# A change to a kernel

A Trainium2 kernel in raw Bass. Each change is traced through the code before it is run; then its result is given, and at the end why.

## The inputs

The reference program's inputs, by name, type and shape:

~~~text
x: float32 [6250, 256]
src: int32 [100000]
dst: int32 [100000]
edge_weight1: float32 [100000, 1]
L0_gnn_mW1: float32 [513, 256]
L0_gnn_mb1: float32 [256]
L0_gnn_ln_g: float32 [256]
L0_gnn_ln_b: float32 [256]
L0_gnn_mW2: float32 [256, 256]
L0_gnn_mb2: float32 [256]
L0_gnn_uW1: float32 [512, 256]
L0_gnn_ub1: float32 [256]
L0_gnn_uW2: float32 [256, 256]
L0_gnn_ub2: float32 [256]
L0_ffn_router_w: float32 [8, 256]
L0_ffn_w1: float32 [8, 256, 256]
L0_ffn_b1: float32 [8, 256]
L0_ffn_w2: float32 [8, 256, 256]
L0_ffn_b2: float32 [8, 256]
~~~

## The kernel

This version passes the check below. Parts that the changes do not touch are left out, as marked.

~~~python
from contextlib import ExitStack
import numpy as np
import concourse.bass as bass
from concourse import mybir
from concourse.alu_op_type import AluOpType as ALU
f32, bf16, i32 = mybir.dt.float32, mybir.dt.bfloat16, mybir.dt.int32
i16 = mybir.dt.int16
ACT = mybir.ActivationFunctionType
AX = mybir.AxisListType
P = 128
N, D, E, X = 6250, 256, 100000, 8
KC = D // P
NB = 125
BK = N // NB
EC = E // NB
CQ = 4
CF = 2 * CQ
GC = 50
NG = EC // GC
SB = 10
NS = GC // SB
GQ = (GC * NB + BK * (CQ - 1)) // CQ
KQ = -(-GQ // P)
LO = CQ * KQ
BX = BK + 1
CT = P // CQ
G = ((E + NG * BK * (CQ - 1)) // CQ + BK * (CT - 1)) // CT
PAIRS = -(-G // 2)
TB = 4
TAILS = -(-PAIRS // TB)
TR = 2 * TB
TP = TAILS
CH = G * CT
SPARE = KQ * P
TABP = -(-G // P)
LD = 11
PADT = 32
PADD = 16 + 2 * LD
MAGIC = float(0x5f3759df)
MSG = 14592
WORK = 17616
EPS = 1e-5
# ... lines 43 to 45 left out
PARTS = [slice(0, 80), slice(80, NB)]
TPARTS = [slice(0, 96), slice(96, TP)]
CB = 2
NC = GC // CB
RI = 4
RG = 4
AC = 10
NP2 = BK // 2
# ... lines 54 to 58 left out
class Step:
    def __init__(self, it, unroll, c):
        self.it, self.unroll, self.c = it, unroll, c
# ... lines 62 to 65 left out
    def of(self, scale=1, add=0):
        const = scale * self.c + add
        return const if isinstance(self.it, int) else self.it * (scale * self.unroll) + const
    def per(self, d, scale=1, add=0):
        const = scale * (self.c // d) + add
        return const if isinstance(self.it, int) else self.it * (scale * self.unroll // d) + const
    def mod(self, k):
        return self.c % k
    def within(self, n):
        return not isinstance(self.it, int) or 0 <= self.c < n
def pipeline(eng, n, depth, unroll, step, enter=None, peel=1):
    first = max(peel, -(-depth // unroll))
    last = (n - 1) // unroll
# ... lines 79 to 93 left out
def wait(eng, sem, value):
    if isinstance(value, int) and value <= 0:
        return
    eng.wait_ge(sem, value)
# ... lines 98 to 101 left out
def gnn_moe_kernel(nc, x, src, dst, edge_w, mW1, mb1, ln_g, ln_b, mW2, mb2, uW1, ub1, uW2, ub2,
                   router_w, w1, b1, w2, b2, out):
    ctx = ExitStack()
    with ctx:
        def sb(name, shape, dt=f32):
            return ctx.enter_context(nc.sbuf_tensor(name, shape, dt))
        def sem(name):
            return ctx.enter_context(nc.semaphore(name))
        ctx.enter_context(nc.allow_non_contiguous_dma(reason="small vectors laid along partitions"))
        recd = nc.dram_tensor("edge_records", (CH + NG * SPARE, CF), f32).ap()
        dstd = nc.dram_tensor("dst_half", (N, D), f32).ap()
        wcd = nc.dram_tensor("edge_weight_column", (3, D), bf16).ap()
        xsd = nc.dram_tensor("routed_tokens", (XT * P, XW), f32).ap()
        yd = nc.dram_tensor("expert_rows", (K2 * N + XD * P, D), f32).ap()
        xtabd = nc.dram_tensor("tile_experts", (P, 1), i32).ap()
# ... lines 117 to 124 stand in the diff
        W2c = sb("W2c", [P, KC, D])
        b2c = sb("b2c", [P, D])
        ub2b = sb("ub2b", [P, D])
        mv1 = sb("mv1", [P, BK, 2])
        ident = sb("ident", [P, P])
# ... lines 130 to 133 left out
        stage = sb("stage", [P, RG, KQ * CF])
        ps = ctx.enter_context(nc.psum_tensor("ps", [P, 8, 512], f32))
        at = [0]
        def cut(floats, shape=None, dt=f32, restart=False, **dims):
            if restart:
                at[0] = 0
            a = work[:, at[0]:at[0] + floats]
            at[0] += floats
            assert at[0] <= WORK
            a = a if dt == f32 else a.bitcast(dt)
            return a.rearrange(shape, **dims) if shape else a
# ... lines 145 to 154 left out
        at[0] = 0
        nch, lc, before, delta, step_of, lcp, fresh = [chunks() for _ in range(7)]
# ... lines 157 to 163 left out
        at[0] = 0
        hi1 = cut(RI * SB * P, "p (r c n) -> p r c n", r=RI, c=SB)
        lov = cut(RI * SB * 2 * LO, "p (r c n f) -> p r c n f", r=RI, c=SB, n=LO)
        assert at[0] == ring_end
        lo1 = cut(2 * SB * LO // 2, "p (r c n) -> p r c n", dt=bf16, r=2, c=SB)
        prod = cut(2 * GC // NS * BK, "p (r c b) -> p r c b", r=2, c=SB)
        val = cut(EC * 2, "p (c f) -> p c f", f=2)
        onesf = cut(P)
        onesh = cut(P // 2, dt=bf16)
# ... lines 173 to 177 left out
        ntile = cut(BK)
        ntilei = cut(BK, dt=i32)
# ... lines 180 to 192 stand in the diff
        at[0] = -(-max(at[0], MSG) // 16) * 16
        tabrow = work[0:1, at[0]:at[0] + PADT + P * TABP].bitcast(i32)
        tabdve = work[0:1, at[0] + PADT + P * TABP:at[0] + PADT + PADD + 2 * P * TABP].bitcast(i32)
        small = [cut(GC, dt=i32) for _ in range(4)]
# ... lines 197 to 217 stand in the diff
        recl = ring[0:TP, 0:2 * TF]
        relt = ring[0:TP, 2 * TF:3 * TF]
        dstt = ring[0:TP, 3 * TF:4 * TF]
# ... lines 221 to 231 left out
        x_in = sem("x_in")
        w_in = sem("w_in")
# ... lines 234 to 238 left out
        rk = sem("vector_chain")
# ... lines 240 to 245 left out
        blk_ready = sem("blk_ready")
        blk_out = sem("blk_out")
        blk_in = sem("blk_in")
        home_ready = sem("chunk_homes")
        rank_ps = sem("positions_summed")
        rank_taken = sem("positions_taken")
        lov_ready = sem("sort_operands")
        sorted_ps = sem("columns_sorted")
        staged = sem("chunks_staged")
        stat_mean = sem("row_means")
        stat_sq = sem("row_spreads")
        scat = [sem(f"scattered{i}") for i in range(RG)]
        scat_done = sem("scat_done")
        recl_in = sem("records_in")
# ... lines 260 to 262 left out
        cols_tr = sem("columns_turned")
        rel_copied = sem("rel_copied")
# ... lines 265 to 287 stand in the diff
                sp.dma_start(srci[e], src.rearrange("(p c) -> p c", p=NB)).then_inc(src_in, 16)
                sp.dma_start(dsti[e], dst.rearrange("(p c) -> p c", p=NB)).then_inc(edges_in, 16)
# ... lines 290 to 297 left out
                for t in range(0, BK, 10):
                    for p in PARTS:
                        sp.dma_start(agg[p, t:t + 10, :], xv[p, t:t + 10, :]).then_inc(x_in, 16)
                for h in range(2):
                    sp.dma_start(W1ab[:, :, h * D:(h + 1) * D],
                                 mW1[h * D:(h + 1) * D, :].rearrange("(k p) n -> p k n", p=P)).then_inc(w_in, 16)
                sp.dma_start(mb1b, mb1.partition_broadcast(P)).then_inc(w_in, 16)
                sp.dma_start(b2c[:, :], mb2.partition_broadcast(P)).then_inc(w_in, 16)
                sp.dma_start(ub2b[:, :], ub2.partition_broadcast(P)).then_inc(w_in, 16)
                sp.dma_start(lng, ln_g.rearrange("(k p) -> p k", p=P)).then_inc(w_in, 16)
                sp.dma_start(lnb, ln_b.rearrange("(k p) -> p k", p=P)).then_inc(w_in, 16)
                sp.dma_start(w1c[0:1], mW1[2 * D:2 * D + 1, :]).then_inc(w_in, 16)
                sp.dma_start(uW1h, uW1[0:D, :].rearrange("(k p) n -> p k n", p=P)).then_inc(u_in, 16)
                sp.wait_ge(wcol_ready, 1)
# ... lines 312 to 353 stand in the diff
            def _(pool):
                nc.gpsimd.memset(rec[:, :, :], 0.0).then_inc(zeros_set, 1)
# ... lines 356 to 358 left out
                nc.gpsimd.memset(ident[:, :], 0.0).then_inc(consts, 1)
                nc.gpsimd.memset(onesh, 1.0).then_inc(consts, 1)
# ... lines 361 to 372 left out
                nc.gpsimd.affine_select(out=ident[:, :], in_=ident[:, :], compare_op=ALU.not_equal, fill=1.0,
                                        base=0, pattern=[[-1, P]], channel_multiplier=1).then_inc(consts, 1)
# ... lines 375 to 380 stand in the diff
                    i = g % RG
                    pool.wait_ge(staged, g + 1)
                    for k in range(KQ):
                        nc.gpsimd.indirect_dma_start(
                            recd, bass.IndirectOffsetOnAxis(ap=home[:, g, k:k + 1], axis=0),
# ... lines 386 to 391 stand in the diff
            @block.vector
            def _(dve):
                done = [0]
                def link(ins):
                    done[0] += 1
                    ins.then_inc(rk, 1)
                    dve.wait_ge(rk, done[0])
# ... lines 399 to 442 left out
                v.tensor_tensor(tt[64:65], lc[64:65, :, 0:BK], step_of[64:65, :, 0:BK], ALU.subtract).then_inc(lc_ready, 1)
# ... lines 444 to 451 left out
                link(v.tensor_tensor_scan(start, onesf[:, 0:BK], ntile, 0.0, ALU.mult, ALU.add))
                link(v.tensor_tensor(start, start, ntile, ALU.subtract))
                ge = cmp.rearrange("p (k b) -> p k b", k=TABP)
# ... lines 455 to 461 stand in the diff
                link(v.tensor_copy(delta[:, :, BK], spare))
                link(v.tensor_copy(step_of[:, :, 0], delta[:, :, 0]))
                link(v.tensor_tensor(step_of[:, :, 1:BX], delta[:, :, 1:BX], delta[:, :, 0:BK], ALU.subtract))
# ... lines 465 to 473 left out
                made = [0]
                def positions(g):
                    dve.wait_ge(rank_ps, g + 1)
                    for s in range(NS + 1):
                        if s < NS:
                            v.tensor_tensor(prod[e, s % 2], one_hot(g)[e, s * SB:(s + 1) * SB, :],
                                            ps[e, s, 0:SB * BK].rearrange("p (c b) -> p c b", c=SB),
                                            ALU.mult).then_inc(rank_taken, 1)
# ... lines 482 to 492 left out
                def operands(g, s):
                    m = g * NS + s
                    r = m % RI
                    wait(dve, sorted_ps, m - RI + 1)
                    wait(dve, lov_ready, m - 1)
                    cols = slice(s * SB, (s + 1) * SB)
                    v.tensor_tensor(lo1[e, m % 2], lof[e, cols].unsqueeze(2).to_broadcast([NB, SB, LO]),
                                    iota_f[e, 0:LO].unsqueeze(1).to_broadcast([NB, SB, LO]), ALU.is_equal).then_inc(rk, 1)
# ... lines 501 to 504 left out
                    done[0] += 1
                    dve.wait_ge(rk, one)
# ... lines 507 to 539 stand in the diff
                                    ALU.mult).then_inc(w2g_ready, 1)
                    v.tensor_scalar(lnbb[:, k], onesf, lnb[:, k:k + 1], None, ALU.mult).then_inc(w2g_ready, 1)
                dve.wait_ge(w2m_ready, 1)
                for k in range(KC):
# ... lines 544 to 551 stand in the diff
                link(v.tensor_scalar(relt.bitcast(i32), packi, 13, None, ALU.arith_shift_right))
                link(v.tensor_scalar(packi, packi, (1 << 13) - 1, None, ALU.bitwise_and))
# ... lines 554 to 562 left out
                link(v.tensor_tensor(wres, wres, rowf[:, 2], ALU.subtract))
                v.tensor_copy(rowf[:, 3], wres).then_inc(rows_ready, 1)
                dve.wait_ge(cols_tr, 2)
# ... lines 566 to 593 stand in the diff
                    act.wait_ge(tt_ps, NG // 2 * (h + 1))
                    nc.scalar.activation(tt[0:NC, NG // 2 * h:NG // 2 * (h + 1), :],
                                         ps[0:NC, 6 + h, 0:NG // 2 * BK].rearrange("p (g b) -> p g b", b=BK),
                                         ACT.Copy).then_inc(tt_ready, 1)
                def mean(t):
                    nc.scalar.activation(ps[e, 7, 0:D], agg[e, t, :], ACT.Copy, scale=-1.0 / D,
                                         accum_out=negm[e, t:t + 1]).then_inc(stat_mean, 1)
                def spread(t):
                    act.wait_ge(stat_mean, t + 1)
# ... lines 603 to 646 stand in the diff
                def position_sums(g):
                    wait(pe, rank_taken, g * NS)
# ... lines 649 to 672 left out
                for h in range(2):
                    pe.wait_ge(tt_ready, h + 1)
# ... lines 675 to 695 stand in the diff
                for k in range(KC):
# ... lines 697 to 702 stand in the diff
                        last = t_.transpose(ps[:, 2 * q + k // 4, k % 4 * TP:(k % 4 + 1) * TP], cols[:, k * P:(k + 1) * P],
# ... lines 704 to 736 stand in the diff
        NEWTON = 3
# ... lines 738 to 752 left out
        tmp = cut(NB8 * 2, "p (r u) -> p r u", r=NB8)
        def messages():
            n_pairs, n_tails = PAIRS, TAILS
            own = []
            def sem(name):
                own.append(nc.alloc_semaphore(name=name))
                return own[-1]
# ... lines 760 to 774 left out
            with nc.Block() as block:
                @block.sync
                def _(sp):
                    def step(m):
                        r = m.mod(RO)
                        wait(sp, pe_steps, m.of(TB, TB - RO * TB))
                        cols = bass.ds(m.of(2 * TB * P), 2 * TB * P)
                        sp.dma_start(ohT[0:NB, r], srcd[0, cols].partition_broadcast(NB)).then_inc(rows_in[r], 16)
                        sp.dma_start(ohT[NB:P, r], wtd[:, cols]).then_inc(rows_in[r], 16)
# ... lines 784 to 795 left out
                    def step(m):
                        if m.within(n_pairs):
                            gather(m)
                    pipeline(pool, n_pairs, 0, RB, step, peel=2)
                @block.vector
                def _(dve):
# ... lines 802 to 807 left out
                    regs = [v.alloc_register(f"block_of_tile{j}") for j in range(16)]
                    offs = [None] * 16
# ... lines 810 to 814 left out
                    def norm(b, k, last):
# ... lines 816 to 823 left out
                        if k == 0:
                            ins = v.scalar_tensor_tensor(out=tmp, in0=ssum[:, now], scalar=1.0 / D ** 2, in1=ssum[:, now],
                                                         op0=ALU.mult, op1=ALU.mult)
                        elif k == 1:
                            ins = v.scalar_tensor_tensor(out=var, in0=ssq[:, now], scalar=1.0 / D, in1=tmp,
                                                         op0=ALU.mult, op1=ALU.subtract)
                        elif k == 2:
                            ins = v.tensor_scalar(var, var, 0.0, EPS, ALU.max, ALU.add)
# ... lines 832 to 839 left out
                        elif t == 1:
                            ins = v.tensor_tensor(tmp, tmp, hvar, ALU.mult)
                        else:
                            ins = v.scalar_tensor_tensor(out=y, in0=tmp, scalar=1.5, in1=y, op0=ALU.add, op1=ALU.mult)
# ... lines 844 to 903 left out
                def _(act):
                    def step(m):
# ... lines 906 to 919 left out
                        if a.within(n_pairs):
                            act.wait_ge(pre_sb, a.of(1, 1))
                            wait(act, nrm, a.per(NB8, LINKS, -LINKS))
# ... lines 923 to 932 left out
                def _(pe):
# ... lines 934 to 944 stand in the diff
                            if m.mod(TB) == 0:
                                pe.wait_ge(ohT_ready, m.per(TB, 1, 1))
                            wait(pe, pre_sb, m.of(1, -1))
                            for u in range(2):
                                o = offs[2 * m.mod(8) + u]
# ... lines 950 to 956 stand in the diff
                            pe.wait_ge(sT_ready, a.of(1, 1))
# ... lines 958 to 980 left out
                    pipeline(pe, n_pairs, LG, 8, step, enter, peel=2)
# ... lines 982 to 988 stand in the diff
            wat[0] += floats
# ... lines 990 to 1015 left out
        cut(0, restart=True)
# ... lines 1017 to 1077 left out
                def step(m):
                    a = m - UA
                    if a.within(NP2):
                        wait(sp, y1b_ready, a.of(1, -1))
                        sp.dma_start(un[a.mod(2)], ud[bass.ds(a.of(), 1)].rearrange("t p k u n -> (t p) k (u n)")).then_inc(un_in[a.mod(2)], 16)
                    s = m.mod(RP)
                    if m.within(NP2):
                        wait(sp, xh_ready, m.of(1, 1 - RP))
                        rows = x[bass.ds(m.of(2 * NB), 2 * NB), :].rearrange("(u p) f -> p u f", p=NB)
                        for p in PARTS:
                            sp.dma_start(xp[s][p], rows[p]).then_inc(xp_in[s], 16)
                        empty_slots(m)
# ... lines 1090 to 1108 left out
                def step(m):
                    a = m - U2
                    if a.within(NP2):
                        pool.wait_ge(var3_ready, a.of(1, 1))
                        nc.gpsimd.tensor_tensor(mv3[n_, bass.ds(a.of(2), 2), 1], var3[a.mod(2)][n_], half3[n_], ALU.pow).then_inc(rstd3_ready, 1)
# ... lines 1114 to 1262 left out
        cut(0, restart=True)
# ... lines 1264 to 1314 left out
                def link(ins):
                    done[0] += 1
                    ins.then_inc(tk, 1)
                    dve.wait_ge(tk, done[0])
# ... lines 1319 to 1379 left out
        RX, RY, RS = 8, 4, 4
        L1, L2H, L2 = 1, 2, 3
        cut(0, restart=True)
# ... lines 1383 to 1389 left out
        hT = cut(2 * 2 * D, "p (r n) -> p r n", r=2)
# ... lines 1391 to 1414 left out
                def step(m):
                    r = m.mod(RX)
                    wait(sp, y_out[m.mod(RY)], m.per(RY, 32, -32))
                    sp.dma_start(xs[:, r], xsd[bass.ds(m.of(2 * P), 2 * P), :].rearrange("(u p) w -> p u w", p=P)).then_inc(xs_in[r], 16)
# ... lines 1419 to 1428 left out
                def step(m):
                    y = m - L2
                    if y.within(XP):
                        r = y.mod(RY)
                        wait_apart(pool, yb_ready, y.of(1, 1), passed_pool)
                        for u in range(2):
                            pool.indirect_dma_start(yd, bass.IndirectOffsetOnAxis(ap=xsr[:, y.mod(RX), u, D:XW], axis=0),
                                                    yb[:, r, u], None).then_inc(y_out[r], 16)
# ... lines 1437 to 1484 left out
                def step(m):
                    if m.within(XP):
                        act.wait_ge(xs_tr, m.of(1, 1))
                        wait(act, h_ps, m.of(1, -1))
                        nc.scalar.activation(xsT[:, m.mod(2)], ps[:, 0, :], ACT.Copy).then_inc(xsT_ready, 1)
                    a = m - L1
                    if a.within(XP):
                        act.wait_ge(hb_ready, a.of(1, 1))
                        wait(act, h_tr, a.of(1, -1))
                        nc.scalar.activation(hg[:, a.mod(2)], hb, ACT.Gelu).then_inc(hg_ready, 1)
                    a = m - L2H
                    if a.within(XP):
                        act.wait_ge(h_tr, a.of(1, 1))
                        wait(act, y_ps, a.of(1, -1))
                        nc.scalar.activation(hT[:, a.mod(2)], ps[:, 2, :], ACT.Copy).then_inc(hT_ready, 1)
# ... lines 1500 to 1554 left out
        cut(0, restart=True)
# ... lines 1556 to 1563 left out
                def step(m):
                    r = m.mod(RF)
                    wait(sp, acc_add, m.of(4, 4 - 4 * RF))
                    rows = yd[bass.ds(m.of(2 * NB * K2), 2 * NB * K2), :]
                    byrow = rows.rearrange("(u p k) n -> p u k n", p=NB, k=K2)
                    for p in PARTS:
                        sp.dma_start(yin[p, r], byrow[p]).then_inc(yin_in[r], 16)
# ... lines 1571 to 1573 left out
                def step(m):
                    r = m.mod(RF)
                    act.wait_ge(acc_add, m.of(4, 4))
                    rows = out[bass.ds(m.of(2 * NB), 2 * NB), :].rearrange("(u p) f -> p u f", p=NB)
                    for p in PARTS:
                        act.dma_start(rows[p], acc[p, r]).then_inc(o_out[r], 16)
# ... lines 1580 to 1585 left out
                def step(m):
                    r = m.mod(RF)
                    dve.wait_ge(yin_in[r], m.per(RF, 32, 32))
                    wait(dve, o_out[r], m.per(RF, 32, 0))
                    for k in range(K2):
                        for u in range(2):
                            t = bass.ds(m.of(2, u), 1)
                            if k:
                                dve.wait_ge(acc_add, m.of(4, u + 1))
                            before = acc[n_, r, u] if k else agg[n_, t, :].rearrange("p t f -> p (t f)")
                            v.scalar_tensor_tensor(out=acc[n_, r, u], in0=yin[n_, r, u, k], scalar=(m1, m2)[k][n_, t],
                                                   in1=before, op0=ALU.mult, op1=ALU.add).then_inc(acc_add, 1)
# ... lines 1598 to 1614 left out
~~~

## The check

Each version is built for the chip and then run in the instruction-level simulator with its race detector on. The run must end, and the outputs must be finite and agree with the reference within bounds. A version can fail by a data race, a semaphore race, a deadlock, NaN or inf, wrong values, a read of memory that it has not written, or a refusal by the build. The simulator fills memory that was never written with NaN and refuses most reads of bytes that still belong to an earlier tile.

## Change 1, to the kernel above

~~~diff
--- before.py
+++ after.py
@@ -117,8 +117,8 @@
         ud = nc.dram_tensor("update_node_half", (NP2, P, KC, 2, NB), f32).ap()
         srcd = nc.dram_tensor("tile_sources", (1, G * P), bf16).ap()
         wtd = nc.dram_tensor("tile_weights", (3, G * P), bf16).ap()
-        tabd = nc.dram_tensor("tile_blocks", (P, TABP), i32).ap()
-        ablk = sb("ablk", [P, 3, BK * D], bf16)
+        tabd = nc.dram_tensor("tile_blocks", (2, P, TABP), i32).ap()
+        ablk = sb("ablk", [P, BK, 3, D], bf16)
         agg = sb("agg", [P, BK, D])
         rec = sb("rec", [P, G, 2])
         work = sb("work", [P, WORK])
@@ -180,13 +180,17 @@
         start = cut(BK)
         gidx = cut(TABP)
         tblk = cut(TABP)
-        tblki = cut(TABP, dt=i32)
+        tblki = cut(2 * TABP, "p (h k) -> p h k", dt=i32, h=2)
         W1ab = cut(KC * 2 * D, "p (k n) -> p k n", k=KC)
         mb1b = cut(D)
+        atmp = mb1b
         lng = cut(KC)
         lnb = cut(KC)
+        late = at[0]
         w1c = cut(D)
         wcp = cut(3 * D // 2, "p (k n) -> p k n", dt=bf16, k=3)
+        uout = work[:, late:late + KC * 2 * NB].rearrange("p (k u n) -> p k u n", k=KC, u=2)
+        mbp = cut(D // 2, dt=bf16)
         uW1h = cut(KC * D, "p (k n) -> p k n", k=KC)
         negm = cut(BK)
         sqs = cut(BK)
@@ -197,21 +201,15 @@
         spot = [cut(GC) for _ in range(3)]
         tt = cut(NG * BK // 2, "p (g b) -> p g b", dt=bf16, g=NG)
         home = cut(NG * KQ, "p (g k) -> p g k", dt=i32, g=NG)
-        ohb = ablk[:, :, :].rearrange("p k n -> p (k n)")
+        ohb = ablk[:, :, :, :].rearrange("p b k n -> p (b k n)")
         ohl = rec[:, :, :].rearrange("p g f -> p (g f)").bitcast(bf16)
         def one_hot(g):
             flat = ohb[:, g * GC * BK:(g + 1) * GC * BK] if g < NG - 1 else ohl[:, 0:GC * BK]
             return flat.rearrange("p (c b) -> p c b", c=GC)
-        vals = val.rearrange("p c f -> p (c f)")
-        hn = [vals[:, 0:D], vals[:, D:2 * D]]
-        bout = [vals[:, 2 * D:3 * D], vals[:, 3 * D:4 * D]]
-        atmp = [vals[:, 4 * D:5 * D], vals[:, 5 * D:6 * D]]
         prods = prod.rearrange("p r c b -> p (r c b)")
-        hnT = [prods[:, 0:KC * NB].rearrange("p (k n) -> p k n", k=KC),
-               prods[:, KC * NB:2 * KC * NB].rearrange("p (k n) -> p k n", k=KC)]
-        uout = [prods[:, (2 + k) * KC * NB:(3 + k) * KC * NB].rearrange("p (f n) -> p f n", f=KC) for k in range(2)]
         tri = prods[:, 0:P]
         los = lo1.rearrange("p r c n -> p (r c n)").bitcast(f32)
+        part = lo1.rearrange("p r c n -> p (r c n)")[:, 0:D]
         lnbb = los[:, 0:KC * P].rearrange("p (k n) -> p k n", k=KC)
         TF = TR * P
         ring = work[:, 0:ring_end]
@@ -265,23 +263,28 @@
         dst_copied = sem("dst_copied")
         var_ready = sem("var_ready")
         std_ready = sem("std_ready")
-        nd = sem("node_chain")
         wcol_ready = sem("wcol_ready")
         wcol_out = sem("wcol_out")
         wcol_in = sem("wcol_in")
         w2g_ready = sem("w2g_ready")
         w2m_ready = sem("w2m_ready")
+        bias_set = sem("bias_set")
+        bias_ready = sem("bias_parts")
+        hn_coef = sem("hn_coefficients")
         hn_ready = sem("hn_ready")
         hn_tr = sem("hn_tr")
         hnT_ready = sem("hnT_ready")
         ab_ready = sem("ab_ready")
-        b_copied = sem("b_copied")
+        b_copied = sem("ab_copied")
+        c2_ready = sem("second_part")
+        c3_ready = sem("third_part")
         a_taken = sem("a_taken")
-        b_stored = [sem("b_stored0"), sem("b_stored1")]
+        b_stored = sem("b_stored")
         u_in = sem("u_in")
         u_ps = sem("u_ps")
         u_copied = sem("u_copied")
-        u_stored = [sem("u_stored0"), sem("u_stored1")]
+        u_stored = sem("u_stored")
+        LATE = BK - NG * NS // 2
         with nc.Block() as block:
             @block.sync
             def _(sp):
@@ -312,42 +315,39 @@
                 sp.dma_start(wcd.rearrange("k n -> (k n)").rearrange("(a n) -> a n", a=1),
                              wcp[0:1].rearrange("p k n -> p (k n)")).then_inc(wcol_out, 16)
                 sp.wait_ge(wcol_out, 16)
-                for k in range(3):
-                    row = wcd[k, :].partition_broadcast(BK).partition_broadcast(P - NB)
-                    sp.dma_start(ablk[NB:P, k, :].rearrange("p (b n) -> p b n", b=BK), row).then_inc(wcol_in, 16)
-                sp.wait_ge(blk_ready, 1)
-                sp.dma_start(tabd, tblki).then_inc(blk_out, 16)
+                row = wcd.rearrange("k n -> (k n)").partition_broadcast(BK).partition_broadcast(P - NB)
+                sp.dma_start(ablk[NB:P, :, :, :].rearrange("p b k n -> p b (k n)"), row).then_inc(wcol_in, 16)
+                sp.wait_ge(blk_ready, 2)
+                sp.dma_start(tabd.rearrange("h p k -> p h k"), tblki).then_inc(blk_out, 16)
+                def stores(t):
+                    sp.wait_ge(b_copied, 2 * (t + 1))
+                    for p in PARTS:
+                        sp.dma_start(dstd[t * NB + p.start:t * NB + p.stop, :], agg[p, t, :]).then_inc(b_stored, 16)
+                    if t % 2:
+                        sp.wait_ge(u_copied, t + 1)
+                        sp.dma_start(ud[t // 2].rearrange("p k u n -> p (k u n)"),
+                                     uout.rearrange("p k u n -> p (k u n)")).then_inc(u_stored, 16)
+                for t in range(BK - LATE):
+                    stores(t)
                 sp.wait_ge(sorted_ps, EC // SB)
                 sp.dma_start(W2raw.rearrange("p (k n) -> p k n", k=KC),
                              mW2.rearrange("(k p) n -> p k n", p=P)).then_inc(w2_in, 16)
+                for t in range(BK - LATE, BK):
+                    stores(t)
                 sp.wait_ge(scat_done, 1)
-                for p in TPARTS:
-                    sp.dma_start(recl[p], recd[0:CH, :].rearrange("(t r) f -> t (r f)", t=TP)[p]).then_inc(recl_in, 16)
                 sp.wait_ge(blk_out, 16)
                 sp.wait_ge(pads_set, 2)
-                tabline = tabd.rearrange("p k -> (p k)").rearrange("(a n) -> a n", a=1)
-                sp.dma_start(tabrow[:, PADT:PADT + P * TABP], tabline).then_inc(blk_in, 16)
-                sp.dma_start(tabdve[:, PADD:PADD + P * TABP], tabline).then_inc(blk_in, 16)
+                tabline = tabd.rearrange("h p k -> h (p k)")
+                sp.dma_start(tabrow[:, PADT:PADT + P * TABP], tabline[0:1]).then_inc(blk_in, 16)
+                sp.dma_start(tabdve[:, PADD:PADD + P * TABP], tabline[1:2]).then_inc(blk_in, 16)
                 for k in range(4):
                     sp.wait_ge(rows_ready, k + 1)
                     line = srcd if k == 0 else wtd[k - 1:k, :]
                     for p in TPARTS:
                         sp.dma_start(line.rearrange("a (t n) -> (a t) n", t=TP)[p], rowf[p, k]).then_inc(rows_out, 16)
-                def step(m):
-                    sp.wait_ge(b_copied, m.of(1, 1))
-                    for p in PARTS:
-                        sp.dma_start(dstd[bass.ds(m.of(NB, p.start), p.stop - p.start), :],
-                                     bout[m.mod(2)][p]).then_inc(b_stored[m.mod(2)], 16)
-                    sp.wait_ge(u_copied, m.of(1, 1))
-                    sp.dma_start(ud[bass.ds(m.per(2), 1), :, :, m.mod(2), :].rearrange("t p f n -> (t p) f n"),
-                                 uout[m.mod(2)]).then_inc(u_stored[m.mod(2)], 16)
-                with sp.Fori(0, BK // 2) as it:
-                    for c in range(2):
-                        step(Step(it, 2, c))
-                for h in range(2):
-                    sp.wait_ge(b_stored[h], 32 * (BK // 2))
-                    sp.wait_ge(u_stored[h], 16 * (BK // 2))
-                sp.wait_ge(wcol_in, 48)
+                sp.wait_ge(b_stored, 32 * BK)
+                sp.wait_ge(u_stored, 16 * NP2)
+                sp.wait_ge(wcol_in, 16)
                 sp.wait_ge(blk_in, 32)
                 sp.wait_ge(rows_out, 128)
             @block.gpsimd
@@ -375,6 +375,26 @@
                 nc.gpsimd.affine_select(out=tri, in_=onesf, compare_op=ALU.is_gt, fill=0.0,
                                         base=0, pattern=[[1, P]], channel_multiplier=-1).then_inc(consts, 1)
                 nc.gpsimd.memset(pick[:, NC - 1:NC], 1.0).then_inc(consts, 1)
+                made = [0]
+                def after(ins):
+                    made[0] += 1
+                    ins.then_inc(bias_set, 1)
+                    pool.wait_ge(bias_set, made[0])
+                pool.wait_ge(w_in, 16 * 8)
+                o, h = slice(0, 1), slice(0, 65)
+                after(nc.gpsimd.tensor_copy(wcp[o, 0], w1c[o]))
+                after(nc.gpsimd.tensor_tensor(w1c[o], w1c[o], wcp[o, 0], ALU.subtract))
+                after(nc.gpsimd.tensor_copy(wcp[o, 1], w1c[o]))
+                after(nc.gpsimd.tensor_tensor(w1c[o], w1c[o], wcp[o, 1], ALU.subtract))
+                nc.gpsimd.tensor_copy(wcp[o, 2], w1c[o]).then_inc(wcol_ready, 1)
+                after(nc.gpsimd.memset(mbp[h], 0.0))
+                for k in range(3):
+                    row = slice(32 * k, 32 * k + 1)
+                    after(nc.gpsimd.tensor_copy(part[h], mb1b[h]))
+                    nc.gpsimd.tensor_copy(mbp[row], part[row]).then_inc(bias_ready, 1)
+                    pool.wait_ge(bias_ready, k + 1)
+                    if k < 2:
+                        after(nc.gpsimd.tensor_tensor(mb1b[h], mb1b[h], part[h], ALU.subtract))
                 pool.wait_ge(home_ready, 1)
                 pool.wait_ge(zeros_out, 64)
                 for g in range(NG):
@@ -386,6 +406,8 @@
                             stage[:, i, k * CF:(k + 1) * CF], None).then_inc(scat[i], 16)
                 for i in range(RG):
                     pool.wait_ge(scat[i], 16 * KQ * (NG // RG))
+                for p in TPARTS:
+                    nc.gpsimd.dma_start(recl[p], recd[0:CH, :].rearrange("(t r) f -> t (r f)", t=TP)[p]).then_inc(recl_in, 16)
                 pool.sem_inc(scat_done, 1)
                 nc.gpsimd.memset(tabrow[:, 0:PADT], 0).then_inc(pads_set, 1)
                 nc.gpsimd.memset(tabdve[:, 0:PADD], 0).then_inc(pads_set, 1)
@@ -455,7 +477,8 @@
                 link(v.tensor_tensor(ge, start.unsqueeze(1).to_broadcast([P, TABP, BK]),
                                      gidx.unsqueeze(2).to_broadcast([P, TABP, BK]), ALU.is_le))
                 link(v.tensor_reduce(out=tblk, in_=ge, axis=AX.X, op=ALU.add))
-                v.tensor_scalar(tblki, tblk, -1.0, float(D), ALU.add, ALU.mult).then_inc(blk_ready, 1)
+                v.tensor_scalar(tblki[:, 0], tblk, -1.0, float(3 * D), ALU.add, ALU.mult).then_inc(blk_ready, 1)
+                v.tensor_scalar(tblki[:, 1], tblk, -1.0, float(D), ALU.add, ALU.mult).then_inc(blk_ready, 1)
                 link(v.tensor_tensor(delta, before, lc, ALU.subtract))
                 link(v.tensor_scalar(start, start, float(CT), None, ALU.mult))
                 link(v.tensor_tensor(delta[:, :, 0:BK], delta[:, :, 0:BK], start.unsqueeze(1).to_broadcast([P, NG, BK]), ALU.add))
@@ -507,33 +530,46 @@
                     v.tensor_tensor(lov[e, r], lo1[e, m % 2].unsqueeze(3).to_broadcast([NB, SB, LO, 2]),
                                     val[e, g * GC + s * SB:g * GC + (s + 1) * SB, :].unsqueeze(2).to_broadcast([NB, SB, LO, 2]),
                                     ALU.mult).then_inc(lov_ready, 1)
-                dve.wait_ge(w_in, 16 * 8)
-                o = slice(0, 1)
-                link(v.tensor_copy(wcp[o, 0], w1c[o]))
-                link(v.tensor_tensor(w1c[o], w1c[o], wcp[o, 0], ALU.subtract))
-                link(v.tensor_copy(wcp[o, 1], w1c[o]))
-                link(v.tensor_tensor(w1c[o], w1c[o], wcp[o, 1], ALU.subtract))
-                v.tensor_copy(wcp[o, 2], w1c[o]).then_inc(wcol_ready, 1)
+                def second(t):
+                    dve.wait_ge(b_copied, 2 * (t + 1))
+                    v.tensor_tensor(atmp[e], ps[e, 6, 0:D], ablk[e, t, 0], ALU.subtract).then_inc(a_taken, 1)
+                def third(t):
+                    dve.wait_ge(c2_ready, t + 1)
+                    v.tensor_tensor(ablk[e, t, 2], atmp[e], ablk[e, t, 1], ALU.subtract).then_inc(c3_ready, 1)
+                def node_parts(m):
+                    if m % 2 == 1 and m >= 3:
+                        t = (m - 3) // 2
+                        if t > 0:
+                            third(t - 1)
+                        second(t)
+                dve.wait_ge(stat_sq, BK)
+                link(v.tensor_scalar(mv1[e, :, 0], negm[e], -1.0, None, ALU.mult))
+                link(v.tensor_scalar(mv1[e, :, 1], sqs[e], 1.0 / D, None, ALU.mult))
+                v.tensor_scalar(mv1[e, :, 1], mv1[e, :, 1], EPS, None, ALU.add).then_inc(var_ready, 1)
                 positions(0)
+                dve.wait_ge(std_ready, 1)
+                link(v.reciprocal(mv1[e, :, 1], mv1[e, :, 1]))
+                v.tensor_tensor(sqs[e], negm[e], mv1[e, :, 1], ALU.mult).then_inc(hn_coef, 1)
                 split_a()
                 split_b()
                 for g in range(NG):
                     for s in range(NS - 2):
                         operands(g, s)
+                        node_parts(g * NS + s)
                     if g + 1 < NG:
                         positions(g + 1)
                     operands(g, NS - 2)
+                    node_parts(g * NS + NS - 2)
                     if g + 1 < NG:
                         split_a()
                     operands(g, NS - 1)
+                    node_parts(g * NS + NS - 1)
                     if g + 1 < NG:
                         dve.wait_ge(lov_ready, (g + 1) * NS)
                         split_b()
-                dve.wait_ge(x_in, 160)
-                dve.wait_ge(stat_sq, BK)
-                link(v.tensor_scalar(mv1[e, :, 0], negm[e], -1.0, None, ALU.mult))
-                link(v.tensor_scalar(mv1[e, :, 1], sqs[e], 1.0 / D, None, ALU.mult))
-                v.tensor_scalar(mv1[e, :, 1], mv1[e, :, 1], EPS, None, ALU.add).then_inc(var_ready, 1)
+                for t in range(BK - LATE - 1, BK - 5):
+                    third(t - 1)
+                    second(t)
                 dve.wait_ge(w2_in, 16)
                 for k in range(KC):
                     v.tensor_scalar(W2g[:, k], W2raw[:, k * D:(k + 1) * D], lng[:, k:k + 1], None,
@@ -544,8 +580,10 @@
                     v.scalar_tensor_tensor(out=W2c[:, k], in0=ps[:, 0, 0:D], scalar=-1.0 / D, in1=W2g[:, k],
                                            op0=ALU.mult, op1=ALU.add)
                 link(v.tensor_tensor(b2c[:, :], b2c[:, :], ps[:, 1, 0:D], ALU.add))
-                dve.wait_ge(std_ready, 1)
-                link(v.reciprocal(mv1[e, :, 1], mv1[e, :, 1]))
+                for t in range(BK - 5, BK):
+                    third(t - 1)
+                    second(t)
+                third(BK - 1)
                 dve.wait_ge(recl_in, 32)
                 pairs = recl.rearrange("p (n f) -> p n f", f=2)
                 link(v.tensor_copy(packi, pairs[:, :, 0]))
@@ -566,28 +604,6 @@
                 for h in range(2):
                     v.tensor_copy(rec[:, :, 1].bitcast(i32).rearrange("p (t k) -> p k t", k=TR)[:, 4 * h:4 * h + 4, :],
                                   ps[:, 2 + h, 0:4 * TP].rearrange("p (k t) -> p k t", k=4)).then_inc(dst_copied, 1)
-                def step(m):
-                    if m.within(BK):
-                        s = m.mod(2)
-                        wait(dve, hn_tr, m.of(1, -1))
-                        t = bass.ds(m.of(), 1)
-                        v.tensor_scalar(hn[s][e], agg[e, t, :].rearrange("p t f -> p (t f)"),
-                                        mv1[e, t, 0], mv1[e, t, 1], ALU.subtract, ALU.mult).then_inc(hn_ready, 1)
-                    a = m - 2
-                    if a.within(BK):
-                        s = a.mod(2)
-                        dve.wait_ge(ab_ready, a.of(1, 1))
-                        t = bass.ds(a.of(D), D)
-                        tmp = atmp[s][e]
-                        v.tensor_tensor(tmp, ps[e, 2 + s, 0:D], mb1b[e], ALU.add).then_inc(a_taken, 1)
-                        dve.wait_ge(a_taken, a.of(1, 1))
-                        for k in range(2):
-                            v.tensor_copy(ablk[e, k, t], tmp).then_inc(nd, 1)
-                            dve.wait_ge(nd, a.of(5, 2 * k + 1))
-                            v.tensor_tensor(tmp, tmp, ablk[e, k, t], ALU.subtract).then_inc(nd, 1)
-                            dve.wait_ge(nd, a.of(5, 2 * k + 2))
-                        v.tensor_copy(ablk[e, 2, t], tmp).then_inc(nd, 1)
-                pipeline(dve, BK, 2, 2, step)
             @block.scalar
             def _(act):
                 for h in range(2):
@@ -603,44 +619,68 @@
                     wait(act, stat_sq, t)
                     nc.scalar.activation(ps[e, 7, D:2 * D], agg[e, t, :], ACT.Square, bias=negm[e, t:t + 1],
                                          accum_out=sqs[e, t:t + 1]).then_inc(stat_sq, 1)
+                def normal(t):
+                    nc.scalar.activation(agg[e, t, :], agg[e, t, :], ACT.Identity, bias=sqs[e, t:t + 1],
+                                         scale=mv1[e, t, 1:2]).then_inc(hn_ready, 1)
+                def turned(t):
+                    act.wait_ge(hn_tr, t + 1)
+                    nc.scalar.activation(agg[:, t, 0:KC * NB], ps[:, 7, 0:KC * NB], ACT.Copy).then_inc(hnT_ready, 1)
+                def update_half(t):
+                    act.wait_ge(u_ps, t + 1)
+                    if t % 2 == 0:
+                        wait(act, u_stored, 16 * (t // 2))
+                    nc.scalar.activation(uout[:, :, t % 2, :], ps[:, 7, D:D + KC * NB].rearrange("p (f n) -> p f n", f=KC),
+                                         ACT.Copy).then_inc(u_copied, 1)
+                def halves(t):
+                    act.wait_ge(ab_ready, t + 1)
+                    act.wait_ge(rank_taken, NS * (min((3 * D * (t + 1) - 1) // (GC * BK), NG - 2) + 1))
+                    nc.scalar.activation(ablk[e, t, 0], ps[e, 6, 0:D], ACT.Copy).then_inc(b_copied, 1)
+                    nc.scalar.activation(agg[e, t, :], ps[e, 6, D:2 * D], ACT.Copy).then_inc(b_copied, 1)
+                def second(t):
+                    act.wait_ge(a_taken, t + 1)
+                    nc.scalar.activation(ablk[e, t, 1], atmp[e], ACT.Copy).then_inc(c2_ready, 1)
                 act.wait_ge(tt_ready, 2)
                 act.wait_ge(x_in, 160)
                 mean(0)
-                for g in range(NG):
-                    for t in range(BK * g // NG, BK * (g + 1) // NG):
-                        act.wait_ge(stat_mean, t + 1)
-                        wait(act, stat_sq, t)
-                        if t + 1 < BK:
-                            mean(t + 1)
-                        spread(t)
-                    act.wait_ge(sorted_ps, (g + 1) * NS)
-                    wait(act, scat[g % RG], 16 * KQ * (g // RG))
-                    nc.scalar.activation(stage[:, g % RG, :], ps[:, 5 + g % 2, 0:2 * LO], ACT.Copy).then_inc(staged, 1)
+                for t in range(BK):
+                    act.wait_ge(stat_mean, t + 1)
+                    wait(act, stat_sq, t)
+                    if t + 1 < BK:
+                        mean(t + 1)
+                    spread(t)
                 act.wait_ge(var_ready, 1)
                 nc.scalar.activation(mv1[0:NB, :, 1], mv1[0:NB, :, 1], ACT.Sqrt).then_inc(std_ready, 1)
+                act.wait_ge(wcol_out, 16)
+                act.wait_ge(bias_ready, 3)
+                act.wait_ge(hn_coef, 1)
+                normal(0)
+                for m in range(NG * NS):
+                    if m % NS == NS - 1:
+                        g = m // NS
+                        act.wait_ge(sorted_ps, m + 1)
+                        wait(act, scat[g % RG], 16 * KQ * (g // RG))
+                        nc.scalar.activation(stage[:, g % RG, :], ps[:, 5, 0:2 * LO], ACT.Copy).then_inc(staged, 1)
+                    t = m // 2
+                    if m % 2 == 0:
+                        turned(t)
+                        if t > 0:
+                            second(t - 1)
+                    else:
+                        normal(t + 1)
+                        update_half(t)
+                        halves(t)
+                for t in range(BK - LATE, BK):
+                    turned(t)
+                    second(t - 1)
+                    if t + 1 < BK:
+                        normal(t + 1)
+                    update_half(t)
+                    halves(t)
+                second(BK - 1)
                 act.wait_ge(cols_tr, 1)
                 for h in range(2):
                     nc.scalar.activation(rec[:, :, 0].rearrange("p (t k) -> p k t", k=TR)[:, 4 * h:4 * h + 4, :],
                                          ps[:, h, 0:4 * TP].rearrange("p (k t) -> p k t", k=4), ACT.Copy).then_inc(rel_copied, 1)
-                def step(m):
-                    s = m.mod(2)
-                    if m.within(BK):
-                        act.wait_ge(hn_tr, m.of(1, 1))
-                        wait(act, ab_ready, m.of(1, -1))
-                        wait(act, u_ps, m.of(1, -1))
-                        nc.scalar.activation(hnT[s], ps[:, 4 + s, 0:KC * NB].rearrange("p (k n) -> p k n", k=KC),
-                                             ACT.Copy).then_inc(hnT_ready, 1)
-                    b = m - 2
-                    if b.within(BK):
-                        act.wait_ge(u_ps, b.of(1, 1))
-                        wait(act, u_stored[b.mod(2)], b.per(2, 16, 0))
-                        nc.scalar.activation(uout[b.mod(2)], ps[:, 6 + b.mod(2), 0:KC * NB].rearrange("p (f n) -> p f n", f=KC),
-                                             ACT.Copy).then_inc(u_copied, 1)
-                        act.wait_ge(a_taken, b.of(1, 1))
-                        wait(act, b_stored[b.mod(2)], b.per(2, 32, 0))
-                        nc.scalar.activation(bout[b.mod(2)][0:NB], ps[0:NB, 2 + b.mod(2), D:2 * D],
-                                             ACT.Copy).then_inc(b_copied, 1)
-                pipeline(act, BK, 2, 2, step, peel=2)
             @block.tensor
             def _(pe):
                 t_ = nc.tensor
@@ -675,21 +715,52 @@
                     t_.matmul(ps[:, h, 0:NG // 2 * BK], onesh[0:NC, :],
                               tt[0:NC, NG // 2 * h:NG // 2 * (h + 1), :].rearrange("p g b -> p (g b)"),
                               start=True, stop=True).then_inc(cnt_ps, 1)
+                def turn(t):
+                    pe.wait_ge(hn_ready, t + 1)
+                    wait(pe, u_copied, t)
+                    for k in range(KC):
+                        last = t_.transpose(ps[:, 7, k * NB:(k + 1) * NB], agg[e, t, k * P:(k + 1) * P], ident[e, e])
+                    last.then_inc(hn_tr, 1)
+                def products(t):
+                    hT = agg[:, t, 0:KC * NB].rearrange("p (k n) -> p k n", k=KC)
+                    pe.wait_ge(hnT_ready, t + 1)
+                    for f in range(KC):
+                        for k in range(KC):
+                            last = t_.matmul(ps[:, 7, D + f * NB:D + (f + 1) * NB], uW1h[:, k, f * P:(f + 1) * P], hT[:, k, :],
+                                             start=(k == 0), stop=(k == KC - 1))
+                    last.then_inc(u_ps, 1)
+                    wait(pe, a_taken, t)
+                    wait(pe, b_copied, 2 * t)
+                    t_.matmul(ps[e, 6, 0:D], onesh[0:65, e], mbp[0:65], start=True, stop=False)
+                    for k in range(KC):
+                        last = t_.matmul(ps[e, 6, :], hT[:, k, :], W1ab[:, k, :], start=False, stop=(k == KC - 1))
+                    last.then_inc(ab_ready, 1)
                 pe.wait_ge(tri_ready, 4)
                 pe.wait_ge(lc_ready, 2)
                 position_sums(0)
+                pe.wait_ge(u_in, 16)
+                pe.wait_ge(w_in, 16 * 8)
+                pe.wait_ge(bias_ready, 3)
                 for g in range(NG):
                     if g + 1 < NG:
                         position_sums(g + 1)
-                    wait(pe, staged, g - 1)
+                    wait(pe, staged, g)
                     for s in range(NS):
-                        pe.wait_ge(lov_ready, g * NS + s + 1)
-                        r = (g * NS + s) % RI
+                        m = g * NS + s
+                        pe.wait_ge(lov_ready, m + 1)
+                        r = m % RI
                         for c in range(SB):
-                            last = t_.matmul(ps[:, 5 + g % 2, 0:2 * LO], hi1[e, r, c, :],
+                            last = t_.matmul(ps[:, 5, 0:2 * LO], hi1[e, r, c, :],
                                              lov[e, r, c].rearrange("p n f -> p (n f)"),
                                              start=(s + c == 0), stop=(s * SB + c == GC - 1))
                         last.then_inc(sorted_ps, 1)
+                        if m % 2 == 0:
+                            turn(m // 2)
+                        else:
+                            products(m // 2)
+                for t in range(BK - LATE, BK - 5):
+                    turn(t)
+                    products(t)
                 pe.wait_ge(w2g_ready, 2 * KC)
                 for k in range(KC):
                     nc.tensor.matmul(ps[:, 0, 0:D], onesf, W2g[:, k], start=(k == 0), stop=(k == KC - 1))
@@ -697,6 +768,9 @@
                     last = nc.tensor.matmul(ps[:, 1, 0:D], lnbb[:, k], W2raw[:, k * D:(k + 1) * D],
                                             start=(k == 0), stop=(k == KC - 1))
                 last.then_inc(w2m_ready, 1)
+                for t in range(BK - 5, BK):
+                    turn(t)
+                    products(t)
                 pe.wait_ge(cols_ready, 1)
                 for q, cols in enumerate((relt, dstt)):
                     for k in range(TR):
@@ -704,33 +778,6 @@
                                             ident[0:TP, 0:TP])
                     last.then_inc(cols_tr, 1)
                 pe.wait_ge(dst_copied, 2)
-                def step(m):
-                    if m.within(BK):
-                        s = m.mod(2)
-                        pe.wait_ge(hn_ready, m.of(1, 1))
-                        wait(pe, hnT_ready, m.of(1, -1))
-                        for k in range(KC):
-                            last = nc.tensor.transpose(ps[:, 4 + s, k * NB:(k + 1) * NB],
-                                                       hn[s][0:NB, k * P:(k + 1) * P], ident[0:NB, 0:NB])
-                        last.then_inc(hn_tr, 1)
-                    a = m - 1
-                    if a.within(BK):
-                        s = a.mod(2)
-                        pe.wait_ge(hnT_ready, a.of(1, 1))
-                        wait(pe, a_taken, a.of(1, -1))
-                        wait(pe, b_copied, a.of(1, -1))
-                        for k in range(KC):
-                            last = nc.tensor.matmul(ps[0:NB, 2 + s, :], hnT[s][:, k, :], W1ab[:, k, :],
-                                                    start=(k == 0), stop=(k == KC - 1))
-                        last.then_inc(ab_ready, 1)
-                        wait(pe, u_copied, a.of(1, -1))
-                        for f in range(KC):
-                            for k in range(KC):
-                                last = nc.tensor.matmul(ps[:, 6 + s, f * NB:(f + 1) * NB], uW1h[:, k, f * P:(f + 1) * P],
-                                                        hnT[s][:, k, :], start=(k == 0), stop=(k == KC - 1))
-                        last.then_inc(u_ps, 1)
-                pe.wait_ge(u_in, 16)
-                pipeline(pe, BK, 1, 2, step)
         RE, RB, RS, RT, RO, RQ = 4, 8, 8, 4, 2, 8
         LP, LS, LX, LC, LM, LZ, LG = 1, 2, 4, 5, 8, 9, 10
         NB8 = 4
@@ -934,11 +981,12 @@
                     t_ = nc.tensor
                     regs = [t_.alloc_register(f"block_of_tile{j}") for j in range(16)]
                     offs = [None] * 16
+                    ablkf = ablk[:, :, :, :].rearrange("p b k n -> p (b k n)")
                     def enter(it):
                         if isinstance(it, int) and 8 * it >= n_pairs:
                             return
                         t_.load(regs, tabrow[0:1, bass.ds(it * 16 + PADT, 16)])
-                        offs[:] = [t_.snap(r, min_val=0, max_val=(BK - 1) * D) for r in regs]
+                        offs[:] = [t_.snap(r, min_val=0, max_val=(BK - 1) * 3 * D) for r in regs]
                     def step(m):
                         if m.within(n_pairs):
                             s = m.mod(2)
@@ -950,7 +998,7 @@
                                 c = (2 * m.mod(TB) + u) * P
                                 for k in range(3):
                                     last = t_.matmul(ps[:, 1 + s, u * D:(u + 1) * D], ohT[:, m.mod(8) // TB, c:c + P],
-                                                     ablk[:, k, bass.ds(o, D)], start=(k == 0), stop=(k == 2))
+                                                     ablkf[:, bass.ds(o + k * D, D)], start=(k == 0), stop=(k == 2))
                         a = m - LM
                         if a.within(n_pairs):
                             s = a.mod(2)
@@ -982,7 +1030,7 @@
             nc.clear_and_free_semaphores(own)
             nc.all_engine_barrier()
         messages()
-        wts = ablk[:, :, :].rearrange("p k n -> p (k n)").bitcast(f32)
+        wts = ablk[:, :, :, :].rearrange("p b k n -> p (b k n)").bitcast(f32)
         wat = [0]
         def wcut(floats, shape=None, **dims):
             a = wts[:, wat[0]:wat[0] + floats]
~~~

### Trace

1. Hunks in order.
 - `tabd` gains a leading 2, and `ablk` becomes [P, 50, 3, 256].
 - `tblki` holds two tables, `atmp` becomes `mb1b`, `uout` sits at `late`, and `mbp` is new.
 - The `vals`/`prods` staging tiles go, and `part` is a view of `lo1`.
 - Semaphores: `bias_set`, `bias_ready`, `hn_coef`, `c2_ready`, `c3_ready` are new; the stores now use one semaphore each.
 - SP stores per block, out of `agg` and `uout`.
 - Pool splits `w1c` and `mb1b`, and loads `recl`.
 - Vector does the statistics first and interleaves `node_parts`.
 - Scalar normalises `agg` in place and copies banks 5, 6 and 7.
 - PE interleaves `turn`/`products`. The message loop indexes `ablkf`.

2. Sizes. NG=16, NS=5, LO=52, SB=10, so LATE = 50-40 = 10. `uout` needs 2*2*125 = 500 floats; `w1c` plus `wcp` give 256+384 = 640, so `mbp` is not touched. Scalar waits `wcol_out` 16 before any `uout` write, and that follows Pool's last `wcp` write. The growth of `work` is 7+128 floats; the cuts around it are partly left out, so the total cannot be formed.

3. Tables. `tblki[:, 0]` is block*768 for PE, `tblki[:, 1]` is block*256 for Vector. `blk_ready` reaches 2 before the store. PE's maximum 49*768 plus 2*256 plus 256 ends at 38400, the size of `ablkf`. The order (b, k, n) agrees with the row broadcast of `wcd`.

4. Does `halves(t)` overwrite live one-hots in `ablk`? Group g lies at 2500g, block t ends at 768(t+1). For t=0 the wait is `rank_taken` 5; t=3 ends in group 1, wait 10; t=39 gives 30719//2500 = 12, wait 65. Vector's `positions(g)` follows `rank_ps`, so PE has finished too. Vector reaches `positions(1)` before m=3, and t=3 comes at m=7. No cycle, and the bytes are free.

5. Normalisation. `negm` is -mean, `sqs` becomes -mean*rstd after `link(reciprocal)`, and `hn_coef` releases Scalar. x*rstd + bias is the old value. `turned(t)` writes `agg[:, t, 0:250]` after `hn_tr`; `halves(t)` writes `agg[e, t]` after `ab_ready`, when both product groups have read hT. The store follows `b_copied` 2(t+1).

6. Bank 7: PE's `turn(t)` waits `u_copied` t, its products wait `hnT_ready` t+1, and Scalar reads after `hn_tr` and `u_ps`. Never two engines at once. Bank 6: products(t) waits `a_taken` t, issued after `b_copied` 2t. Bank 5: `wait(pe, staged, g)` matches the stage copy at m=5g-1.

7. Accumulation in bank 6: the bias matmul has start=True on columns 0:256 with M=125. The Trainium skill's PSUM page says the flag clears the bits of the whole bank over the written quadrants, so columns 256:512 are overwritten by the k=0 product and then added to. Rows 0, 32, 64 of `mbp` carry the three parts, the rest is 0. The value is right.

8. Deadlock, first trips. PE m=0: sort, turn(0) needs hn_ready 1, given by `normal(0)`. Scalar m=1: normal(1), update_half(0), halves(0). Scalar m=2: turned(1), second(0) needs a_taken 1, given by Vector after operands at m=3; those need `rank_ps` 2, which PE issued before its first sort. PE m=3: products(1) needs hnT_ready 2 and a_taken 1. Middle: at m=38 Scalar's second(18) needs a_taken 19, from Vector's node_parts(39), whose operands need sorted_ps 36. Met.

9. Last trips: Vector's loop ends with second(38) at m=79, then t=39..44, then 45..49. Scalar ends second(38) at m=78 and continues with t=40, second(39). PE does 40..44, the W2 products, then 45..49. The counts agree. SP stores 0..39 before `W2raw`, whose wait is sorted_ps 80, and nothing in those stores needs `w2_in`.

10. New Pool code. `pool.wait_ge(w_in, 128)` matches eight DMAs. Each dependent pair goes through `after` or `bias_ready`. All operands are SBUF, start partitions 0, 32, 64. But `part` is `lo1...[:, 0:D]`: bf16 elements 0..255 on partitions 0..64. Slot 0 of `lo1` is elements 0..519, and `operands(0, 0)` writes `lo1[e, 0]`. What keeps Vector from writing there while Pool is still rounding the bias?

11. Vector's waits on other engines from `stat_sq` on, before `operands(0, 0)`, taken back to Pool:
 - `stat_sq` 50: from Scalar, which has waited only `tt_ready` and `x_in`.
 - `rank_ps` 1: PE's `position_sums(0)` stands before `pe.wait_ge(bias_ready, 3)`.
 - `std_ready` 1: the Sqrt stands before Scalar's `wcol_out` and `bias_ready` waits.
 - In `operands`, `sorted_ps` -3 and `lov_ready` -1 are skipped.
 The removed `dve.wait_ge(w_in, 16 * 8)` orders nothing now. `split_a`, `split_b` and the end of `positions` are partly left out; they are unchanged and cannot name the new `bias_ready`, and Pool's next increments (scatters) depend on `staged`, hence on a sort.

12. From m=4 on, `sorted_ps` 1 does carry PE's `bias_ready` wait. Slots 0 of m=0 and m=2 come before that. So Pool's writes `tensor_copy(part[h], mb1b[h])` and reads `tensor_copy(mbp[row], part[row])` are unordered with Vector's write of `lo1[e, 0]`. On a late `w_in`, the bias parts would mix with one-hot bits. In practice Pool may be long done while Scalar runs 50 statistics, but nothing enforces that.

13. `recl` by Pool: issued after all `scat` waits, so every sort has been read; Vector waits `recl_in` 32. `atmp` on `mb1b`: the first `second(0)` follows `b_copied` 2, hence `ab_ready` and `bias_ready` 3. Both close.

14. Weighing. The pipeline on PE, Scalar and Vector holds up, and the values look right. The one fault found is the unordered use of `lo1` slot 0 as `part` by Pool against Vector's first `operands`. It is met before any later stage, and a detector that follows semaphores should report it. The remaining doubt is a hidden ordering or a detector that looks only at overlapping times. The forecast is a data race.

Verdict before the run: it fails with a data race (chance of passing: 32 in 100).

### Result

The version failed with a data race.

~~~text
RaceCondition: Single-core race (core 0)
WRITE(work) without proper synchronization with prior op READ(work) which is Pool instruction #28, but this WRITE is only synchronized with Pool instructions through #20.
Prior Instruction I-343 :  PL TensorCopy wait:S[bias_set]>=6 out=[dt.bfloat16@work_set+29750:[[35232, 1], [1, 256]]] in=[dt.bfloat16@work_set+18560:[[35232, 1], [1, 256]]]  update:S[bias_parts]++1
Current Instruction I-1239 : DVE TensorTensor wait:S[vector_chain]>=91 out=[dt.bfloat16@work_set+18560:[[35232, 125], [1, 520]]] in=[dt.float32@work_set+15916:[[17616, 125], [1, 10], [0, 52]], dt.float32@iota_f_set:[[128, 125], [0, 10], [1, 52]]] op=AluOpType.is_equal  update:S[vector_chain]++1
~~~

## Trying a fix

Steps 10 to 12 found it: Pool #28 reads `part` at 18560, and `operands(0, 0)`, ordered only through #20, overwrites it. Vector must wait for `bias_ready` 3. Likewise `second(t)` rewrites `atmp`, read by `third(t - 1)`, without waiting on `c3_ready`; that reuse gets its wait too.

~~~diff
--- before.py
+++ after.py
@@ -533,4 +533,5 @@
                 def second(t):
                     dve.wait_ge(b_copied, 2 * (t + 1))
+                    wait(dve, c3_ready, t)
                     v.tensor_tensor(atmp[e], ps[e, 6, 0:D], ablk[e, t, 0], ALU.subtract).then_inc(a_taken, 1)
                 def third(t):
@@ -551,4 +552,5 @@
                 link(v.reciprocal(mv1[e, :, 1], mv1[e, :, 1]))
                 v.tensor_tensor(sqs[e], negm[e], mv1[e, :, 1], ALU.mult).then_inc(hn_coef, 1)
+                dve.wait_ge(bias_ready, 3)
                 split_a()
                 split_b()
~~~

The third `bias_ready` increment follows every use of `part`, because Pool waits between its steps, so the reported write becomes ordered. Pool gives it before `home_ready`, needing `w_in`, so no cycle shows. `c3_ready` t always comes from a `third` that Vector has already issued; at t=0 the wait is skipped. No space changes. The remaining risk is a later fault that the early stop hid, in the bank 6 accumulation or in left-out lines. Chance of passing: 77 in 100.

The patched version stopped with an error in the simulator.

~~~text
RuntimeError: I-4372: start=False matmul into ps accumulates into some of its elements and overwrites others (their has_written bits differ): an earlier matmul of the group wrote a different footprint
~~~

### A second try, on top of the first

The first fault is gone: the race no longer stops the run, and another fault that it hid now shows. I-4372 is very likely the k=0 product in `products`, the only printed group whose footprint changes. The bias matmul clears the bits of bank 6 and sets them on columns 0:256 only. The k=0 product then covers 0:512 with `start=False`: it would add on 0:256 and overwrite 256:512. Step 7 expects that sum, but the simulator refuses one matmul that does both. The repair here gives each `start=False` matmul uniform bits. Starting with the k=0 product over all 512 columns sets every bit; the bias then only adds on 0:256, and the last product adds everywhere and closes the group. A wider bias operand would need more space.

~~~diff
--- before.py
+++ after.py
@@ -734,7 +734,8 @@
                     wait(pe, a_taken, t)
                     wait(pe, b_copied, 2 * t)
-                    t_.matmul(ps[e, 6, 0:D], onesh[0:65, e], mbp[0:65], start=True, stop=False)
                     for k in range(KC):
-                        last = t_.matmul(ps[e, 6, :], hT[:, k, :], W1ab[:, k, :], start=False, stop=(k == KC - 1))
+                        last = t_.matmul(ps[e, 6, :], hT[:, k, :], W1ab[:, k, :], start=(k == 0), stop=(k == KC - 1))
+                        if k == 0:
+                            t_.matmul(ps[e, 6, 0:D], onesh[0:65, e], mbp[0:65], start=False, stop=False)
                     last.then_inc(ab_ready, 1)
                 pe.wait_ge(tri_ready, 4)
~~~

With KC = 2 the order becomes product, bias, product. All three write the same 125 partitions, so every `start=False` matmul meets only set bits, and `last` still carries `ab_ready` on the final one. Waits, counts and space stay as they were; only the order of the fp32 additions changes. The group in bank 7 already has uniform footprints. What remains is a later fault not reached so far, in the stores, the last trips or the message loop. Chance of passing: 80 in 100.

The patched version passed the check.

The run confirms both orders: the race cured by `dve.wait_ge(bias_ready, 3)`, and I-4372 cured by the new matmul order, the only lines that differ between the tries. The `c3_ready` wait was tested by no run alone and may be more order than needed. Vector now stays behind Pool's bias split before `split_a`, giving up that overlap; the rest of the change stands. The patched version was not run on a chip. That Pool waits on no Vector work before the split rested partly on left-out lines.

## Why change 1 failed

Two rules decide the case. For the race, it is the one in the Trainium skill's architecture overview: engines run in parallel and synchronize only through semaphores. Before the change Vector did the `w1c` split, the bias was not split there, and this Pool use of `lo1` did not exist. A chip is exposed as well: late bias loads could put one-hot bits into `mbp`, though timing may often hide it.

The second fault is a group that widens. The Trainium skill's PSUM page has a matmul without the clearing flag add where the written-bit is set and overwrite where it is clear, element by element. By that rule the old order in bank 6 gives the intended sum, but the check's simulator, which follows the bits, refuses one matmul that does both. For this fault the new order satisfies the check; it does not mend a sum that the rule makes wrong. Before the change the group in `ps[0:NB, 2 + s, :]` had no bias matmul: each product covered the same columns, and the first had `start=(k == 0)`.

The trace in hindsight. The forecast was right, by the real cause. Steps 10 to 12 decided it: the overlap in `lo1` slot 0, then Vector's waits from `stat_sq` on taken back to their producers. Step 11 is false in "which has waited only `tt_ready` and `x_in`": Scalar has also waited `tt_ps`, and its own `stat_mean` and `stat_sq`. None carries Pool's bias work, so the finding stands. Step 11 also rested on left-out lines of `positions` and the splits; the message confirms the missing order.

Step 14's "The pipeline on PE, Scalar and Vector holds up" is false under the check: the race was not the only fault. Step 7 saw that the k=0 product would overwrite half its columns and add on the other half, and called the value right; it did not ask whether the check admits such a matmul. The race hid that refusal. The trace also left the write of `atmp` in `second(t)` after its read in `third(t-1)` unexamined; no run settles whether that needed a wait, since the patched version has one.

To carry over. When work moves to another engine and borrows a view of an existing buffer as scratch, take every wait before the owner's first write of those bytes back to its producer, and check that one of them follows the borrower's last use. When a matmul joins an accumulation group, check that each matmul without the clearing flag finds its written-bits all set or all clear over its own footprint; letting the first matmul cover the whole footprint is one way.
